# A change to a kernel

A Trainium2 kernel in Tile for eight cores. Each change is traced through the code before it is run; then its result is given, and at the end why.

## The inputs

From the reference program:

~~~python
kernel_name = 'mk_xattn_ffn_d1_seqx_r4_da4cec'
~~~

The reference program's inputs, by name, type and shape, before any split over the cores:

~~~text
x: bfloat16 [16, 100, 256]
ctx_1024: bfloat16 [16, 361, 256]
L0_xattn_Wq: bfloat16 [256, 256]
L0_xattn_bq: bfloat16 [256]
L0_xattn_Wk: bfloat16 [256, 256]
L0_xattn_bk: bfloat16 [256]
L0_xattn_Wv: bfloat16 [256, 256]
L0_xattn_bv: bfloat16 [256]
L0_xattn_Wo: bfloat16 [256, 256]
L0_xattn_bo: bfloat16 [256]
L0_ffn_gate_w: bfloat16 [32, 256]
L0_ffn_gate_bias: bfloat16 [32]
L0_ffn_w_gate: bfloat16 [32, 128, 256]
L0_ffn_w_up: bfloat16 [32, 128, 256]
L0_ffn_w_down: bfloat16 [32, 256, 128]
L0_ffn_sh_gate: bfloat16 [256, 256]
L0_ffn_sh_up: bfloat16 [256, 256]
L0_ffn_sh_down: bfloat16 [256, 256]
~~~

## The kernel

This version passes the check below.

~~~python
import concourse.bass as bass
import concourse.tile as tile
from concourse import mybir
from concourse.libnrt import get_dma_mask_from_physical, logical_to_physical_core_id
F32 = mybir.dt.float32
BF = mybir.dt.bfloat16
FH = mybir.dt.float16
ACT = mybir.ActivationFunctionType
ALU = mybir.AluOpType
AX = mybir.AxisListType
ALL = [list(range(8))]
ENG = mybir.EngineType
NEG = -1e30
T = 100
NE = 4
def input_shard_spec():
    eight = ("core_a", "core_b", "hbm")
    return {
        "x": (eight, None, None),
        "ctx_1024": (eight, None, None),
        "L0_ffn_w_gate": (eight, None, None),
        "L0_ffn_w_up": (eight, None, None),
        "L0_ffn_w_down": (eight, None, None),
    }
def kernel(tc, ins, outs):
    nc = tc.nc
    out = outs[0]
    V, S, G, PE, SP = nc.vector, nc.scalar, nc.gpsimd, nc.tensor, nc.sync
    with tc.tile_pool(name="cst", bufs=1) as cst, \
            tc.tile_pool(name="wk", bufs=2) as wk, \
            tc.tile_pool(name="ex", bufs=9) as exp_, \
            tc.tile_pool(name="psA", bufs=4, space=bass.MemoryType.PSUM) as psA, \
            tc.tile_pool(name="psB", bufs=2, space=bass.MemoryType.PSUM) as psB, \
            tc.tile_pool(name="psY", bufs=2, space=bass.MemoryType.PSUM) as psY, \
            tc.manual_schedule(engines={ENG.PE, ENG.DVE, ENG.Activation, ENG.Pool, ENG.SP}):
        def bank(pool, dt=F32):
            return pool.tile([128, 512 if dt == F32 else 1024], dt, name="bank")
        steps = []
        def at(t, fn, *args):
            steps.append((t, len(steps), fn, args))
        def load(eng, name, shape, src):
            t = cst.tile(shape, BF, name=name)
            eng.dma_start(out=t[:], in_=src)
            return t
        W = {n: ins["L0_" + n] for n in ("xattn_Wq", "xattn_Wk", "xattn_Wv", "xattn_Wo", "xattn_bq", "xattn_bk",
                                         "xattn_bv", "xattn_bo", "ffn_gate_w", "ffn_gate_bias", "ffn_w_gate",
                                         "ffn_w_up", "ffn_w_down", "ffn_sh_gate", "ffn_sh_up", "ffn_sh_down")}
        bqk = cst.tile([128, 2, 2], BF, name="bqk")
        xt = load(SP, "xt", [T, 2, 256], ins["x"][:, :, :].rearrange("b t d -> t b d"))
        cx = load(S, "cx", [T, 2, 256], ins["ctx_1024"][:, 0:T, :].rearrange("b t d -> t b d"))
        wkk = load(SP, "wkk", [128, 2, 256], W["xattn_Wk"][:, :].rearrange("(c p) n -> p c n", p=128))
        S.dma_start(out=bqk[:, :, 1], in_=W["xattn_bk"][:].rearrange("(c p) -> p c", p=128))
        wq = load(SP, "wq", [128, 2, 256], W["xattn_Wq"][:, :].rearrange("(c p) n -> p c n", p=128))
        S.dma_start(out=bqk[:, :, 0], in_=W["xattn_bq"][:].rearrange("(c p) -> p c", p=128))
        wng = load(SP, "wng", [128, NE, 256], W["ffn_w_gate"][:, :, :].rearrange("e i h -> i e h"))
        wnu = load(SP, "wnu", [128, NE, 256], W["ffn_w_up"][:, :, :].rearrange("e i h -> i e h"))
        wnd = load(SP, "wnd", [128, NE, 2, 128], W["ffn_w_down"][:, :, :].rearrange("e (p c) i -> p e c i", c=2))
        wv = load(SP, "wv", [128, 2, 256], W["xattn_Wv"][:, :].rearrange("(c p) n -> p c n", p=128))
        bvb = load(SP, "bvb", [T, 256], W["xattn_bv"][:].unsqueeze(0).to_broadcast([T, 256]))
        wo = load(SP, "wo", [128, 2, 256], W["xattn_Wo"][:, :].rearrange("(c p) n -> p c n", p=128))
        bob = load(SP, "bob", [T, 256], W["xattn_bo"][:].unsqueeze(0).to_broadcast([T, 256]))
        gwn = load(SP, "gwn", [32, 256], W["ffn_gate_w"][:, :])
        gbb = load(SP, "gbb", [T, 32], W["ffn_gate_bias"][:].unsqueeze(0).to_broadcast([T, 32]))
        sng = load(SP, "sng", [128, 2, 256], W["ffn_sh_gate"][:, :].rearrange("(s i) h -> i s h", i=128))
        snu = load(SP, "snu", [128, 2, 256], W["ffn_sh_up"][:, :].rearrange("(s i) h -> i s h", i=128))
        snd = load(SP, "snd", [128, 2, 256], W["ffn_sh_down"][:, :].rearrange("(p c) i -> p c i", c=2))
        idf = cst.tile([128, 128], F32, name="idf")
        V.memset(idf[:], 0.0)
        mkq = cst.tile([T, T], BF, name="mkq")
        V.memset(mkq[:], 0.0)
        mkk = cst.tile([T, T], BF, name="mkk")
        V.memset(mkk[:], 0.0)
        half = cst.tile([T, 2], F32, name="half")
        V.memset(half[:], -0.5)
        warm = cst.tile([T, 2], F32, name="warm")
        S.activation(out=warm[:], in_=half[:], func=ACT.Exp)
        G.affine_select(out=idf[:], in_=idf[:], compare_op=ALU.not_equal, fill=1.0, base=0,
                        pattern=[[-1, 128]], channel_multiplier=1)
        G.affine_select(out=mkq[:], in_=mkq[:], compare_op=ALU.is_ge, fill=NEG, base=0,
                        pattern=[[-1, T]], channel_multiplier=1)
        G.affine_select(out=mkk[:], in_=mkk[:], compare_op=ALU.is_ge, fill=NEG, base=0,
                        pattern=[[1, T]], channel_multiplier=-1)
        one = cst.tile([128, 2], F32, name="one")
        V.memset(one[:, 0:1], 0.0)
        V.memset(one[:, 1:2], 1.0)
        for j in range(4):
            V.memset(one[32 * j:32 * j + 16, 0:1], 1.0)
            V.memset(one[32 * j:32 * j + 16, 1:2], 0.0)
        oneq = cst.tile([128, 2], F32, name="oneq")
        V.tensor_scalar(out=oneq[:], in0=one[:], scalar1=0.25, scalar2=None, op0=ALU.mult)
        mst = [cst.tile([T, 2, 272], FH, name=f"mst{b}") for b in range(2)]
        cmb = [cst.tile([T, 128], FH, name=f"cmb{b}") for b in range(2)]
        gsp = [cst.tile([T, 12], F32, name=f"gsp{b}") for b in range(2)]
        tog = [cst.tile([T, 8], F32, name=f"tog{b}") for b in range(2)]
        V.memset(mst[0][:], 0.0)
        idb = cst.tile([128, 128], BF, name="idb")
        V.tensor_copy(out=idb[:], in_=idf[:])
        idh = cst.tile([128, 128], FH, name="idh")
        V.tensor_copy(out=idh[:], in_=idf[:])
        va = cst.tile([T, 2, 16, 17], FH, name="va")
        bkf = cst.tile([128, 2, 2], F32, name="bkf")
        bqp = cst.tile([128, 2, 2], F32, name="bqp")
        def more_constants():
            G.memset(va[:, :, :, 16:17], 1.0)
            G.memset(mst[1][:], 0.0)
            for b in range(2):
                G.memset(cmb[b][:], 0.0)
                G.memset(gsp[b][:], -1e30)
        def biases():
            for p in range(2):
                V.tensor_scalar(out=bkf[:, :, p], in0=bqk[:, :, 1], scalar1=1.0, scalar2=one[:, p:p + 1],
                                op0=ALU.add, op1=ALU.mult)
            V.tensor_scalar(out=bkf[:], in0=bkf[:], scalar1=-1.0, scalar2=None, op0=ALU.add)
            for p in range(2):
                V.tensor_scalar(out=bqp[:, :, p], in0=bqk[:, :, 0], scalar1=oneq[:, p:p + 1], scalar2=None,
                                op0=ALU.mult)
        def normalise(t, dst, src):
            st = wk.tile([T, 6], F32, name="st")
            mv = wk.tile([T, 2], F32, name="mv")
            ve = wk.tile([T, 1], F32, name="ve")
            rs = wk.tile([T, 1], F32, name="rs")
            at(t, lambda: V.bn_stats(out=st[:], in_=src))
            at(t + .40, lambda: V.bn_aggr(out=mv[:], in_=st[:]))
            at(t + .54, lambda: V.tensor_scalar(out=ve[:], in0=mv[:, 1:2], scalar1=1e-5, scalar2=None, op0=ALU.add))
            at(t + .75, lambda: G.tensor_tensor(out=rs[:], in0=ve[:], in1=half[:, 0:1], op=ALU.pow))
            at(t + 1.40, lambda: V.tensor_scalar(out=dst, in0=src, scalar1=mv[:, 0:1], scalar2=rs[:],
                                                 op0=ALU.subtract, op1=ALU.mult))
        xn = cst.tile([T, 2, 256], FH, name="xn")
        xnT = [cst.tile([128, 2, T], FH, name=f"xnT{b}") for b in range(2)]
        qq = [cst.tile([128, 2, 2, T], FH, name=f"qq{b}") for b in range(2)]
        kk = [cst.tile([128, 2, 2, T], FH, name=f"kk{p}") for p in range(2)]
        ctT = cst.tile([128, 2, 200], BF, name="ctT")
        def ctx_transposed():
            ps = bank(psY, BF)
            for c in range(2):
                for b in range(2):
                    PE.transpose(out=ps[:, c * 200 + b * T:c * 200 + (b + 1) * T],
                                 in_=cx[:, b, 128 * c:128 * c + 128], identity=idb[0:T, 0:T])
            S.copy(out=ctT[:].rearrange("p c t -> p (c t)"), in_=ps[:, 0:400])
        def masked(m, dst, src, mul, add):
            if m == 0:
                V.tensor_scalar(out=dst, in0=src, scalar1=mul, scalar2=add, op0=ALU.mult, op1=ALU.add)
            else:
                S.activation(out=dst, in_=src, func=ACT.Identity, scale=mul, bias=add)
        def keys(t, m):
            box = []
            def mm():
                box.append(bank(psY))
                for c in range(2):
                    PE.matmul(box[0][:, 0:200], wkk[:, c, 128 * m:128 * m + 128], ctT[:, c, :],
                              start=c == 0, stop=c == 1)
            def evac(p):
                masked(m, kk[p][:, m].rearrange("p b k -> p (b k)"), box[0][:, 0:200],
                       one[:, p:p + 1], bkf[:, m, p:p + 1])
            at(t, mm)
            for p in range(2):
                at(t + .7 + .4 * p, evac, p)
        def x_transposed(b):
            ps = bank(psB, FH)
            for c in range(2):
                PE.transpose(out=ps[:, T * c:T * c + T], in_=xn[:, b, 128 * c:128 * c + 128],
                             identity=idh[0:T, 0:T])
            V.tensor_copy(out=xnT[b][:].rearrange("p c t -> p (c t)"), in_=ps[:, 0:200])
        def queries(t, b, m, dt=.6):
            box = []
            def mm():
                box.append(bank(psB))
                for c in range(2):
                    PE.matmul(box[0][:, 0:T], wq[:, c, 128 * m:128 * m + 128], xnT[b][:, c, :],
                              start=c == 0, stop=c == 1)
            def evac(p):
                masked(m, qq[b][:, p, m, :], box[0][:, 0:T], oneq[:, p:p + 1], bqp[:, m, p:p + 1])
            at(t, mm)
            for p in range(2):
                at(t + dt + .3 * p, evac, p)
        mine = [cst.tile([128, 768], BF, name=f"mine{k}") for k in range(NE)]
        wall = [cst.tile([128, 8, 768], BF, name=f"wall{k}") for k in range(NE)]
        wsh = cst.tile([128, 2, 768], BF, name="wsh")
        every = [cst.tile([T, 7, 256], BF, name=f"every{b}") for b in range(2)]
        ob = [cst.tile([T, 256], BF, name=f"ob{b}") for b in range(2)]
        def transpose6(t, dst, g, u, d, eng, gap=(0, 0, 0)):
            box = []
            def pair(n, two):
                if not box:
                    box.append(bank(psY, BF))
                for i, src in enumerate(two):
                    PE.transpose(out=box[0][:, 256 * n + 128 * i:256 * n + 128 * i + 128], in_=src, identity=idb[:])
            def copy():
                if eng is S:
                    S.copy(out=dst, in_=box[0][:, 0:768])
                else:
                    V.tensor_copy(out=dst, in_=box[0][:, 0:768])
            at(t + gap[0], pair, 0, (g[:, 0:128], g[:, 128:256]))
            at(t + gap[1], pair, 1, (u[:, 0:128], u[:, 128:256]))
            at(t + gap[2], pair, 2, d)
            at(t + gap[2] + .45, copy)
        def send(k):
            cc.remote_dma_broadcast_einops(wall[k][:], mine[k][:], remote_sem=cc.sems[k], repeat="R p f -> S p R f")
        x1 = cst.tile([T, 2, 256], F32, name="x1")
        h32 = cst.tile([T, 2, 256], F32, name="h32")
        hT = cst.tile([128, 2, 2, T], FH, name="hT")
        hTf = cst.tile([128, 2, 2, T], F32, name="hTf")
        xb = cst.tile([T, 2, 256], F32, name="xb")
        gwT = cst.tile([128, 2, 32], F32, name="gwT")
        cT = [cst.tile([128, T], FH, name=f"cT{b}") for b in range(2)]
        mq4 = mkq[:].unsqueeze(1).to_broadcast([T, 4, T])
        mk4 = mkk[:].unsqueeze(1).to_broadcast([T, 4, T])
        def attend(b, t1, tm1, tmax, t2, tm2, t3):
            ps1 = [None] * 4
            ps2 = [None] * 4
            q2 = wk.tile([128, 2, 2, T], FH, name="q2")
            pt = wk.tile([T, 4, 400], FH, name="pt")
            def view(ps):
                return ps[0:T, 0:400].rearrange("q (p c k) -> q p c k", p=2, c=2)
            def masks(ps, j, m4):
                ps[j] = bank(psA)
                PE.matmul(ps[j][0:T, 0:400].rearrange("q (s k) -> q s k", s=4), idb[0:T, 0:T], m4,
                          start=True, stop=False)
            def scores1(p, c):
                for j in range(4):
                    r = slice(32 * j, 32 * j + 32)
                    PE.matmul(view(ps1[j])[:, p, c, :], qq[b][r, p, c, :], kk[p][r, c, b, :],
                              start=False, stop=p == 1 and c == 1)
            def rowmax(j):
                V.tensor_reduce(
                    out=mst[b][:, :, 0:256].rearrange("q p (c x) -> q p c x", c=2)[:, :, :, 32 * j + 16],
                    in_=view(ps1[j]), axis=AX.X, op=ALU.max)
            def maxT():
                box["pm"] = bank(psB)
                pm = box["pm"]
                for p in range(2):
                    for c in range(2):
                        s = 2 * p + c
                        PE.matmul(pm[:, T * s:T * s + T],
                                  mst[b][:, p, 16 * p + 128 * c:16 * p + 128 * c + 128],
                                  idh[0:T, 0:T], start=True, stop=True)
            def addmax():
                pm = box["pm"]
                V.tensor_tensor(out=q2[:].rearrange("x p c q -> x (p c q)"),
                                in0=qq[b][:].rearrange("x p c q -> x (p c q)"), in1=pm[:, 0:400], op=ALU.add)
            def scores2(p, c):
                for j in range(4):
                    r = slice(32 * j, 32 * j + 32)
                    PE.matmul(view(ps2[j])[:, p, c, :], kk[p][r, c, b, :], q2[r, p, c, :],
                              start=False, stop=p == 1 and c == 1)
            def expo(j):
                S.activation(out=pt[:, j, :], in_=ps2[j][0:T, 0:400], func=ACT.Exp)
            box = {}
            for j in range(4):
                at(tm1[j], masks, ps1, j, mq4)
                at(tmax[j], rowmax, j)
                at(tm2[j], masks, ps2, j, mk4)
                at(t2 + 1.3 + .39 * j, expo, j)
            for p in range(2):
                for c in range(2):
                    at(t1 + .05 * (2 * p + c), scores1, p, c)
                    at(t2 + 1.05 + .05 * (2 * p + c), scores2, p, c)
            at(t2, maxT)
            at(t2 + .5, addmax)
            rz = wk.tile([T, 16], F32, name="rz")
            on = wk.tile([T, 256], FH, name="on")
            oT = wk.tile([128, 2, T], FH, name="oT")
            def values(j):
                if j == 0:
                    box["po"] = bank(psB)
                for p in range(2):
                    for c in range(2):
                        s, h = 2 * p + c, 8 * c + 2 * j + p
                        PE.matmul(box["po"][0:T, 17 * h:17 * h + 17], pt[:, j, T * s:T * s + T], va[:, b, h, :],
                                  start=True, stop=True)
            def norm_o():
                pv = box["po"][0:T, 0:272].rearrange("q (h d) -> q h d", d=17)
                V.reciprocal(out=rz[:], in_=pv[:, :, 16])
                V.tensor_tensor(out=on[:].rearrange("q (h d) -> q h d", d=16), in0=pv[:, :, 0:16],
                                in1=rz[:].unsqueeze(2).to_broadcast([T, 16, 16]), op=ALU.mult)
            def oTs():
                ps = bank(psB, FH)
                for c in range(2):
                    PE.transpose(out=ps[:, T * c:T * c + T], in_=on[:, 128 * c:128 * c + 128],
                                 identity=idh[0:T, 0:T])
                V.tensor_copy(out=oT[:].rearrange("p c t -> p (c t)"), in_=ps[:, 0:200])
            def project_o():
                pw = bank(psB)
                for c in range(2):
                    PE.matmul(pw[0:T, 0:256], oT[:, c, :], wo[:, c, :], start=c == 0, stop=c == 1)
                V.tensor_tensor(out=x1[:, b, :], in0=pw[0:T, 0:256], in1=xb[:, b, :], op=ALU.add)
            def hTs():
                ps = bank(psB)
                for c in range(2):
                    PE.transpose(out=ps[:, T * c:T * c + T], in_=h32[:, b, 128 * c:128 * c + 128],
                                 identity=idf[0:T, 0:T])
                S.copy(out=hT[:, b].rearrange("x c t -> x (c t)"), in_=ps[:, 0:200])
                V.tensor_copy(out=hTf[:, b].rearrange("x c t -> x (c t)"), in_=ps[:, 0:200])
            for j in range(4):
                at(t2 + 1.8 + .39 * j, values, j)
            at(t3, norm_o)
            at(t3 + .75, oTs)
            at(t3 + 1.2, project_o)
            normalise(t3 + 1.9, h32[:, b, :], x1[:, b, :])
            at(t3 + 3.7, hTs)
            route(b, t3 + 4.4)
        def project_v(b):
            G.tensor_tensor(out=xb[:, b, :], in0=xt[:, b, :], in1=bob[:], op=ALU.add)
            ps = bank(psB)
            for c in range(2):
                PE.matmul(ps[0:T, 0:256], ctT[:, c, T * b:T * b + T], wv[:, c, :], start=c == 0, stop=c == 1)
            V.tensor_tensor(out=va[:, b, :, 0:16], in0=ps[0:T, 0:256].rearrange("k (h d) -> k h d", d=16),
                            in1=bvb[:].rearrange("k (h d) -> k h d", d=16), op=ALU.add)
        def gate_transposed():
            ps = bank(psB, BF)
            for c in range(2):
                PE.transpose(out=ps[:, 32 * c:32 * c + 32], in_=gwn[:, 128 * c:128 * c + 128],
                             identity=idb[0:32, 0:32])
            V.tensor_copy(out=gwT[:].rearrange("p c e -> p (c e)"), in_=ps[:, 0:64])
        def route(b, t):
            ex = wk.tile([T, 32], F32, name="ex")
            sc = wk.tile([T, 32], F32, name="sc")
            sb = wk.tile([T, 32], F32, name="sb")
            q4 = sb[:].rearrange("t (g m) -> t g m", m=4)
            hl = wk.tile([T, 2, 8, 2], F32, name="hl")
            m1 = wk.tile([T, 2, 8], F32, name="m1")
            m2 = wk.tile([T, 8], F32, name="m2")
            gm = wk.tile([T, 12], F32, name="gm")
            ma = wk.tile([T, 32], F32, name="ma")
            toe = wk.tile([T, 8], F32, name="toe")
            mr = wk.tile([T, 32], F32, name="mr")
            w = wk.tile([T, 32], F32, name="w")
            wsum = wk.tile([T, 1], F32, name="wsum")
            def logits():
                pl = bank(psB)
                for c in range(2):
                    PE.matmul(pl[0:T, 0:32], hTf[:, b, c, :], gwT[:, c, :], start=c == 0, stop=c == 1)
                S.activation(out=ex[:], in_=pl[0:T, 0:32], func=ACT.Exp, scale=-1.0)
            def transposed():
                ps = bank(psB, FH)
                PE.transpose(out=ps[:, 0:T], in_=cmb[b][:], identity=idh[0:T, 0:T])
                V.tensor_copy(out=cT[b][:], in_=ps[:, 0:T])
            at(t, logits)
            chain = (
                lambda: V.tensor_scalar(out=ex[:], in0=ex[:], scalar1=1.0, scalar2=None, op0=ALU.add),
                lambda: V.reciprocal(out=sc[:], in_=ex[:]),
                lambda: V.tensor_tensor(out=sb[:], in0=sc[:], in1=gbb[:], op=ALU.add),
                lambda: V.tensor_tensor(out=hl[:, 0], in0=q4[:, :, 0:2], in1=q4[:, :, 2:4], op=ALU.max),
                lambda: V.tensor_tensor(out=hl[:, 1], in0=q4[:, :, 0:2], in1=q4[:, :, 2:4], op=ALU.min),
                lambda: V.tensor_tensor(out=m1[:], in0=hl[:, :, :, 0], in1=hl[:, :, :, 1], op=ALU.max),
                lambda: V.tensor_tensor(out=m2[:], in0=hl[:, 0, :, 0], in1=hl[:, 0, :, 1], op=ALU.min),
                lambda: V.tensor_tensor(out=m2[:], in0=m2[:], in1=m1[:, 1], op=ALU.max),
                lambda: V.tensor_tensor(out=gsp[b][:, 0:8], in0=m1[:, 0], in1=m2[:], op=ALU.add),
                lambda: V.max(out=tog[b][:], in_=gsp[b][:, 0:8]),
                lambda: V.memset(tog[b][:, 4:8], -1e30),
                lambda: V.match_replace(out=gm[:], in_to_replace=tog[b][:], in_values=gsp[b][:], imm_value=-2e30),
                lambda: V.scalar_tensor_tensor(out=ma[:].rearrange("t (g m) -> t g m", m=4),
                                               in0=gm[:, 0:8].unsqueeze(2).to_broadcast([T, 8, 4]), scalar=-1e29,
                                               in1=q4, op0=ALU.is_le, op1=ALU.mult),
                lambda: V.max(out=toe[:], in_=ma[:]),
                lambda: V.match_replace(out=mr[:], in_to_replace=toe[:], in_values=ma[:], imm_value=-1e30),
                lambda: V.scalar_tensor_tensor(out=w[:], in0=mr[:], scalar=-1e29, in1=sc[:],
                                               op0=ALU.is_le, op1=ALU.mult, accum_out=wsum[:]),
                lambda: V.tensor_scalar(out=wsum[:], in0=wsum[:], scalar1=1e-20, scalar2=None, op0=ALU.add),
                lambda: V.reciprocal(out=wsum[:], in_=wsum[:]),
                lambda: V.tensor_scalar(out=cmb[b][:, 0:32], in0=w[:], scalar1=wsum[:], scalar2=1.25,
                                        op0=ALU.mult, op1=ALU.mult),
            )
            for i, fn in enumerate(chain):
                at(t + .75 + .22 * i, fn)
            at(t + .8 + .22 * len(chain), transposed)
        yy = [None, None]
        a1s = {}
        def weights(n):
            if n == 0:
                return None, [wsh[:, s, :] for s in range(2)]
            k, m = divmod(n - 1, 2)
            rs = range(4 * m, 4 * m + 4)
            return [4 * r + k for r in rs], [wall[k][:, r, :] for r in rs]
        def up(b, n):
            es, wts = weights(n)
            nt = len(wts) * T
            pg = bank(psA)
            pu = bank(psA)
            th = exp_.tile([128, 400], FH, name="th")
            us = exp_.tile([128, 400], FH, name="us")
            gs = exp_.tile([128, 400], FH, name="gs")
            a1 = exp_.tile([128, 400], FH, name="a1")
            a1s[b, n] = a1
            for o, ps in ((0, pg), (256, pu)):
                for i, w_ in enumerate(wts):
                    for c in range(2):
                        PE.matmul(ps[:, T * i:T * i + T], w_[:, o + 128 * c:o + 128 * c + 128], hT[:, b, c, :],
                                  start=c == 0, stop=c == 1)
            S.activation(out=th[:, 0:nt], in_=pg[:, 0:nt], func=ACT.Tanh, scale=0.5)
            S.mul(out=us[:, 0:nt], in_=pu[:, 0:nt], mul=0.5 if es is None else 1.0)
            V.scalar_tensor_tensor(out=gs[:, 0:nt], in0=th[:, 0:nt], scalar=1.0, in1=pg[:, 0:nt],
                                   op0=ALU.add, op1=ALU.mult)
            V.tensor_tensor(out=a1[:, 0:nt], in0=gs[:, 0:nt], in1=us[:, 0:nt], op=ALU.mult)
        def scale(b, n):
            es, wts = weights(n)
            if es is None:
                return
            pc = bank(psB)
            for i, e in enumerate(es):
                PE.matmul(pc[:, T * i:T * i + T], idh[:, e:e + 1].to_broadcast([128, 128]), cT[b][:],
                          start=True, stop=True)
            cs = exp_.tile([128, 400], FH, name="cs")
            S.copy(out=cs[:], in_=pc[:, 0:400])
            act = exp_.tile([128, 400], FH, name="act")
            (V if b == 1 and n > 5 else G).tensor_tensor(out=act[:], in0=a1s[b, n][:], in1=cs[:], op=ALU.mult)
            a1s[b, n] = act
        def down(b, n):
            es, wts = weights(n)
            if n == 0:
                yy[b] = bank(psY)
            act = a1s[b, n]
            for i, w_ in enumerate(wts):
                for c in range(2):
                    PE.matmul(yy[b][:, T * c:T * c + T], w_[:, 512 + 128 * c:512 + 128 * c + 128],
                              act[:, T * i:T * i + T], start=n == 0 and i == 0 and c == 0,
                              stop=n == 8 and i == 3 and c == 1)
        def finish(b):
            yT = wk.tile([128, 2, T], FH, name="yT")
            V.tensor_copy(out=yT[:].rearrange("p c t -> p (c t)"), in_=yy[b][:, 0:200])
            ps = bank(psB, FH)
            for c in range(2):
                PE.transpose(out=ps[0:T, 128 * c:128 * c + 128], in_=yT[:, c, :], identity=idh[:])
            V.tensor_tensor(out=ob[b][:].rearrange("t (h c) -> t c h", c=2),
                            in0=ps[0:T, 0:256].rearrange("t (c h) -> t c h", c=2),
                            in1=x1[:, b, :].rearrange("t (h c) -> t c h", c=2), op=ALU.add)
        ov = out[:, :, :].rearrange("(r b) t h -> t r b h", r=8)
        def gather(b):
            for arm in tc.SwitchCoreId([mybir.EngineType.Pool, mybir.EngineType.SP], n=128):
                rank = arm.logical % 8
                phys = [logical_to_physical_core_id(arm.logical - rank + r) for r in range(8)]
                mask = [get_dma_mask_from_physical(phys[r], phys[0]) for r in range(8)]
                if rank:
                    cc.remote_dma(every[b][:, rank - 1, :], ob[b][:], remote_sem=cc.sems[NE + b],
                                  pid=phys[0] % 8, routing_id=arm.pa.rid, dma_engine_mask=mask[rank])
                else:
                    SP.dma_start(out=ov[:, 0, b, :], in_=ob[b][:])
                    cc.wait_inc(cc.sems[NE + b], sum(bin(m).count("1") for m in mask[1:]), acquire=[every[b][:]])
                    SP.dma_start(out=ov[:, 1:8, b, :], in_=every[b][:])
        normalise(10.9, xn[:, 0, :], xt[:, 0, :])
        normalise(11.25, xn[:, 1, :], xt[:, 1, :])
        at(11.5, ctx_transposed)
        at(12.1, biases)
        at(12.6, more_constants)
        keys(12.45, 0)
        at(12.7, x_transposed, 0)
        keys(12.9, 1)
        queries(13.4, 0, 0)
        queries(13.5, 0, 1)
        for k in range(NE):
            transpose6((14.05, 15.4, 16.4, 17.3)[k], mine[k][:], wng[:, k, :], wnu[:, k, :],
                       (wnd[:, k, 0, :], wnd[:, k, 1, :]), S, ((0, .25, .8), (0, 0, 0), (0, 0, 0), (0, 0, 0))[k])
            at((15.9, 16.9, 17.6, 18.3)[k], send, k)
        at(17.0, x_transposed, 1)
        queries(17.75, 1, 0, 1.0)
        queries(17.8, 1, 1, .5)
        at(19.0, project_v, 0)
        at(20.9, project_v, 1)
        for s in range(2):
            transpose6(21.4 + .7 * s, wsh[:, s, :], sng[:, s, :], snu[:, s, :],
                       (snd[:, 0, 128 * s:128 * s + 128], snd[:, 1, 128 * s:128 * s + 128]), S)
        at(21.3, gate_transposed)
        attend(0, 15.0, (10.8, 10.9, 11.9, 12.0), (15.3, 15.8, 16.3, 16.8), 17.4, (16.0, 16.5, 17.0, 17.3), 21.0)
        attend(1, 21.0, (19.4, 19.8, 20.2, 20.6), (21.6, 22.1, 23.0, 24.3), 24.8, (22.2, 22.7, 23.6, 24.8), 28.3)
        seq = [(up, 0, 0), (up, 0, 1), (up, 0, 2), (up, 0, 3), (up, 0, 4), (down, 0, 0)]
        for n in range(1, 5):
            seq += [(scale, 0, n), (up, 0, n + 4), (down, 0, n)]
        seq += [(up, 1, 0), (down, 1, 0)]
        for n in range(5, 9):
            seq += [(scale, 0, n), (up, 1, n - 4), (down, 0, n)]
        seq += [(finish, 0), (gather, 0)]
        for n in range(1, 5):
            seq += [(scale, 1, n), (up, 1, n + 4), (down, 1, n)]
        seq += [(scale, 1, 5), (scale, 1, 6)]
        for n in range(5, 9):
            seq += [(down, 1, n)] + ([(scale, 1, n + 2)] if n < 7 else [])
        seq += [(finish, 1), (gather, 1)]
        cost = {up: .82, scale: .2, down: .41, finish: .2, gather: 0}
        t = 26.4
        for fn, *args in seq:
            at(t, fn, *args)
            t += cost[fn]
        with tc.collective(replica_groups=ALL, shared_outs=[w[:] for w in wall + every], sems=NE + 2) as cc:
            for k, (_, _, fn, args) in enumerate(sorted(steps, key=lambda s: s[:2])):
                fn(*args)
                if fn is send and args[0] == NE - 1:
                    for k in range(NE):
                        cc.wait_inc(cc.sems[k], 16, acquire=[wall[k][:]])
~~~

## The check

Each version is built for the chip and then run in the instruction-level simulator with its race detector on. The run must end, and the outputs must be finite and agree with the reference within bounds. A version can fail by a data race, a semaphore race, a deadlock, NaN or inf, wrong values, a read of memory that it has not written, or a refusal by the build. The simulator fills memory that was never written with NaN and refuses most reads of bytes that still belong to an earlier tile. Tile gives a tile its slot at its first write; tiles of one tag take their slots in the order in which the code first writes them, while other ready work may be reordered; a deadlock over slots is found when the kernel is built. The race detector takes semaphore waits and drains, with what follows from them, as order. Queue order serves between TensorE's matmuls and transposes, except in the row-tile case below; on another engine it does not order a compute instruction's write after an earlier compute instruction's read, whatever the distance. It also counts as data races, when nothing orders them, two engines on one PSUM bank and 32-partition quadrant, reads included; two matmuls from different row tiles of one tiling mode into one bank and quadrant; and two Pool instructions in which different Q7 cores both read or both write the same 16 partitions, the cores being counted from each operand's start partition. A wait on an engine's compute instruction covers its earlier compute instructions. Most reads of SBUF or PSUM bytes last written under another tensor's name are refused, padding included.

## Change 1, to the kernel above

~~~diff
--- before.py
+++ after.py
@@ -1,3 +1,4 @@
+import heapq
 import concourse.bass as bass
 import concourse.tile as tile
 from concourse import mybir
@@ -38,6 +39,7 @@
         steps = []
         def at(t, fn, *args):
             steps.append((t, len(steps), fn, args))
+        later = at
         def load(eng, name, shape, src):
             t = cst.tile(shape, BF, name=name)
             eng.dma_start(out=t[:], in_=src)
@@ -137,8 +139,8 @@
                     PE.transpose(out=ps[:, c * 200 + b * T:c * 200 + (b + 1) * T],
                                  in_=cx[:, b, 128 * c:128 * c + 128], identity=idb[0:T, 0:T])
             S.copy(out=ctT[:].rearrange("p c t -> p (c t)"), in_=ps[:, 0:400])
-        def masked(m, dst, src, mul, add):
-            if m == 0:
+        def masked(on_vector, dst, src, mul, add):
+            if on_vector:
                 V.tensor_scalar(out=dst, in0=src, scalar1=mul, scalar2=add, op0=ALU.mult, op1=ALU.add)
             else:
                 S.activation(out=dst, in_=src, func=ACT.Identity, scale=mul, bias=add)
@@ -150,7 +152,7 @@
                     PE.matmul(box[0][:, 0:200], wkk[:, c, 128 * m:128 * m + 128], ctT[:, c, :],
                               start=c == 0, stop=c == 1)
             def evac(p):
-                masked(m, kk[p][:, m].rearrange("p b k -> p (b k)"), box[0][:, 0:200],
+                masked(m == 0, kk[p][:, m].rearrange("p b k -> p (b k)"), box[0][:, 0:200],
                        one[:, p:p + 1], bkf[:, m, p:p + 1])
             at(t, mm)
             for p in range(2):
@@ -169,7 +171,7 @@
                     PE.matmul(box[0][:, 0:T], wq[:, c, 128 * m:128 * m + 128], xnT[b][:, c, :],
                               start=c == 0, stop=c == 1)
             def evac(p):
-                masked(m, qq[b][:, p, m, :], box[0][:, 0:T], oneq[:, p:p + 1], bqp[:, m, p:p + 1])
+                masked(m == 0 or b == 1, qq[b][:, p, m, :], box[0][:, 0:T], oneq[:, p:p + 1], bqp[:, m, p:p + 1])
             at(t, mm)
             for p in range(2):
                 at(t + dt + .3 * p, evac, p)
@@ -250,7 +252,7 @@
                 at(tm1[j], masks, ps1, j, mq4)
                 at(tmax[j], rowmax, j)
                 at(tm2[j], masks, ps2, j, mk4)
-                at(t2 + 1.3 + .39 * j, expo, j)
+                at(t2 + 1.5 + .39 * j, expo, j)
             for p in range(2):
                 for c in range(2):
                     at(t1 + .05 * (2 * p + c), scores1, p, c)
@@ -292,20 +294,25 @@
                 S.copy(out=hT[:, b].rearrange("x c t -> x (c t)"), in_=ps[:, 0:200])
                 V.tensor_copy(out=hTf[:, b].rearrange("x c t -> x (c t)"), in_=ps[:, 0:200])
             for j in range(4):
-                at(t2 + 1.8 + .39 * j, values, j)
+                at(t2 + 2.0 + .39 * j, values, j)
             at(t3, norm_o)
-            at(t3 + .75, oTs)
-            at(t3 + 1.2, project_o)
-            normalise(t3 + 1.9, h32[:, b, :], x1[:, b, :])
-            at(t3 + 3.7, hTs)
-            route(b, t3 + 4.4)
-        def project_v(b):
-            G.tensor_tensor(out=xb[:, b, :], in0=xt[:, b, :], in1=bob[:], op=ALU.add)
-            ps = bank(psB)
-            for c in range(2):
-                PE.matmul(ps[0:T, 0:256], ctT[:, c, T * b:T * b + T], wv[:, c, :], start=c == 0, stop=c == 1)
-            V.tensor_tensor(out=va[:, b, :, 0:16], in0=ps[0:T, 0:256].rearrange("k (h d) -> k h d", d=16),
-                            in1=bvb[:].rearrange("k (h d) -> k h d", d=16), op=ALU.add)
+            at(t3 + .7, oTs)
+            at(t3 + 1.3, project_o)
+            normalise(t3 + 2.25, h32[:, b, :], x1[:, b, :])
+            at(t3 + 4.15, hTs)
+            route(b, t3 + 5.3)
+        def project_v(t, b, t_add):
+            box = []
+            def mm():
+                box.append(bank(psB))
+                for c in range(2):
+                    PE.matmul(box[0][0:T, 0:256], ctT[:, c, T * b:T * b + T], wv[:, c, :], start=c == 0, stop=c == 1)
+            def add():
+                V.tensor_tensor(out=va[:, b, :, 0:16], in0=box[0][0:T, 0:256].rearrange("k (h d) -> k h d", d=16),
+                                in1=bvb[:].rearrange("k (h d) -> k h d", d=16), op=ALU.add)
+                G.tensor_tensor(out=xb[:, b, :], in0=xt[:, b, :], in1=bob[:], op=ALU.add)
+            at(t, mm)
+            at(t_add, add)
         def gate_transposed():
             ps = bank(psB, BF)
             for c in range(2):
@@ -387,11 +394,11 @@
                     for c in range(2):
                         PE.matmul(ps[:, T * i:T * i + T], w_[:, o + 128 * c:o + 128 * c + 128], hT[:, b, c, :],
                                   start=c == 0, stop=c == 1)
-            S.activation(out=th[:, 0:nt], in_=pg[:, 0:nt], func=ACT.Tanh, scale=0.5)
-            S.mul(out=us[:, 0:nt], in_=pu[:, 0:nt], mul=0.5 if es is None else 1.0)
-            V.scalar_tensor_tensor(out=gs[:, 0:nt], in0=th[:, 0:nt], scalar=1.0, in1=pg[:, 0:nt],
-                                   op0=ALU.add, op1=ALU.mult)
-            V.tensor_tensor(out=a1[:, 0:nt], in0=gs[:, 0:nt], in1=us[:, 0:nt], op=ALU.mult)
+            later(.5, lambda: S.activation(out=th[:, 0:nt], in_=pg[:, 0:nt], func=ACT.Tanh, scale=0.5))
+            later(.9, lambda: S.mul(out=us[:, 0:nt], in_=pu[:, 0:nt], mul=0.5 if es is None else 1.0))
+            later(1.0, lambda: V.scalar_tensor_tensor(out=gs[:, 0:nt], in0=th[:, 0:nt], scalar=1.0, in1=pg[:, 0:nt],
+                                                      op0=ALU.add, op1=ALU.mult))
+            later(1.4, lambda: V.tensor_tensor(out=a1[:, 0:nt], in0=gs[:, 0:nt], in1=us[:, 0:nt], op=ALU.mult))
         def scale(b, n):
             es, wts = weights(n)
             if es is None:
@@ -401,10 +408,12 @@
                 PE.matmul(pc[:, T * i:T * i + T], idh[:, e:e + 1].to_broadcast([128, 128]), cT[b][:],
                           start=True, stop=True)
             cs = exp_.tile([128, 400], FH, name="cs")
-            S.copy(out=cs[:], in_=pc[:, 0:400])
             act = exp_.tile([128, 400], FH, name="act")
-            (V if b == 1 and n > 5 else G).tensor_tensor(out=act[:], in0=a1s[b, n][:], in1=cs[:], op=ALU.mult)
+            a1 = a1s[b, n]
             a1s[b, n] = act
+            eng = V if b == 1 and n > 6 else G
+            later(.3, lambda: S.copy(out=cs[:], in_=pc[:, 0:400]))
+            later(.7, lambda: eng.tensor_tensor(out=act[:], in0=a1[:], in1=cs[:], op=ALU.mult))
         def down(b, n):
             es, wts = weights(n)
             if n == 0:
@@ -448,41 +457,52 @@
         queries(13.4, 0, 0)
         queries(13.5, 0, 1)
         for k in range(NE):
-            transpose6((14.05, 15.4, 16.4, 17.3)[k], mine[k][:], wng[:, k, :], wnu[:, k, :],
+            transpose6((14.05, 15.9, 16.9, 18.7)[k], mine[k][:], wng[:, k, :], wnu[:, k, :],
                        (wnd[:, k, 0, :], wnd[:, k, 1, :]), S, ((0, .25, .8), (0, 0, 0), (0, 0, 0), (0, 0, 0))[k])
-            at((15.9, 16.9, 17.6, 18.3)[k], send, k)
-        at(17.0, x_transposed, 1)
-        queries(17.75, 1, 0, 1.0)
-        queries(17.8, 1, 1, .5)
-        at(19.0, project_v, 0)
-        at(20.9, project_v, 1)
+            at((16.4, 17.6, 18.6, 19.6)[k], send, k)
+        project_v(16.5, 0, 18.1)
+        at(19.5, x_transposed, 1)
+        queries(20.0, 1, 0, .3)
+        queries(20.05, 1, 1, .9)
+        project_v(21.0, 1, 21.5)
         for s in range(2):
-            transpose6(21.4 + .7 * s, wsh[:, s, :], sng[:, s, :], snu[:, s, :],
+            transpose6(22.5 + .2 * s, wsh[:, s, :], sng[:, s, :], snu[:, s, :],
                        (snd[:, 0, 128 * s:128 * s + 128], snd[:, 1, 128 * s:128 * s + 128]), S)
-        at(21.3, gate_transposed)
-        attend(0, 15.0, (10.8, 10.9, 11.9, 12.0), (15.3, 15.8, 16.3, 16.8), 17.4, (16.0, 16.5, 17.0, 17.3), 21.0)
-        attend(1, 21.0, (19.4, 19.8, 20.2, 20.6), (21.6, 22.1, 23.0, 24.3), 24.8, (22.2, 22.7, 23.6, 24.8), 28.3)
-        seq = [(up, 0, 0), (up, 0, 1), (up, 0, 2), (up, 0, 3), (up, 0, 4), (down, 0, 0)]
-        for n in range(1, 5):
-            seq += [(scale, 0, n), (up, 0, n + 4), (down, 0, n)]
-        seq += [(up, 1, 0), (down, 1, 0)]
-        for n in range(5, 9):
-            seq += [(scale, 0, n), (up, 1, n - 4), (down, 0, n)]
-        seq += [(finish, 0), (gather, 0)]
-        for n in range(1, 5):
-            seq += [(scale, 1, n), (up, 1, n + 4), (down, 1, n)]
-        seq += [(scale, 1, 5), (scale, 1, 6)]
-        for n in range(5, 9):
-            seq += [(down, 1, n)] + ([(scale, 1, n + 2)] if n < 7 else [])
-        seq += [(finish, 1), (gather, 1)]
+        at(23.45, gate_transposed)
+        attend(0, 15.2, (10.8, 10.9, 11.9, 12.0), (16.1, 16.6, 17.1, 17.6), 18.1, (16.7, 17.7, 18.2, 18.3), 21.7)
+        attend(1, 21.75, (20.15, 20.55, 20.95, 21.3), (22.4, 23.0, 24.75, 25.2), 25.7, (22.95, 23.6, 25.3, 25.8),
+               28.9)
+        seq = [[(up, 0, 0)]] + [[(up, 0, n)] for n in range(1, 6)]
+        ups = [(0, 6), (0, 7), (0, 8)] + [(1, n) for n in range(9)]
+        tiles = [(b, n) for b in range(2) for n in range(1, 9)]
+        seq[3].append((down, 0, 0))
+        for i, (b, n) in enumerate(tiles):
+            step = [(scale, b, n)]
+            if i < len(ups):
+                step.append((up, *ups[i]))
+            if i:
+                step.append((down, *tiles[i - 1]))
+            if (b, n) == (1, 1):
+                step += [(finish, 0), (gather, 0), (down, 1, 0)]
+            seq.append(step)
+        seq.append([(down, 1, 8), (finish, 1), (gather, 1)])
         cost = {up: .82, scale: .2, down: .41, finish: .2, gather: 0}
-        t = 26.4
-        for fn, *args in seq:
-            at(t, fn, *args)
-            t += cost[fn]
+        t = 27.4
+        for step in seq:
+            for fn, *args in step:
+                at(t, fn, *args)
+                t += cost[fn]
         with tc.collective(replica_groups=ALL, shared_outs=[w[:] for w in wall + every], sems=NE + 2) as cc:
-            for k, (_, _, fn, args) in enumerate(sorted(steps, key=lambda s: s[:2])):
+            todo = [(t, i, fn, args) for t, i, fn, args in steps]
+            heapq.heapify(todo)
+            count = len(todo)
+            while todo:
+                now, _, fn, args = heapq.heappop(todo)
+                del steps[:]
                 fn(*args)
+                for dt, _, f, a in steps:
+                    heapq.heappush(todo, (now + dt, count, f, a))
+                    count += 1
                 if fn is send and args[0] == NE - 1:
                     for k in range(NE):
                         cc.wait_inc(cc.sems[k], 16, acquire=[wall[k][:]])
~~~

### Trace

1. Hunks in order.
- `import heapq` and `later = at`: names only.
- `masked(on_vector, ...)`: picks the engine for evacuating `kk` and `qq`. For `b == 1` both halves now go to VectorE.
- `attend`: `expo` +.2, `values` +.2, and the tail (`project_o`, `normalise`, `hTs`, `route`) is later. Touches psA, psB, `pt`, `x1`, `h32`.
- `project_v`: split into `mm` and `add`. Touches psB, `va`, `xb`.
- `up`: four readers deferred by `later` (.5, .9, 1.0, 1.4). Touches psA and tags th, us, gs, a1.
- `scale`: the copy is deferred by .3 and the multiply by .7. Touches psB and tags cs, act.
- The times, the `seq` builder and the main loop (a heap that adds `now + dt`).

2. Heap loop. `todo` is a fresh list, and `del steps[:]` empties the list that `at` appends to. After each `fn(*args)`, the new entries are pushed with `now + dt` and a unique `count`, so functions are never compared. The lambdas capture locals of one call of `up` or `scale`, and `a1 = a1s[b, n]` is saved before `a1s[b, n] = act`. The mechanism is sound. Deferred work is therefore written into the program at start + dt, and every consumer must come later than that in the heap.

3. `masked`. Operands are PSUM source, `[P,1]` fp32 scalars and an FH SBUF destination, on VectorE. The Trainium skill's VectorE page allows such per-partition scalars, and there is only one PSUM tensor input. The evacuations for b=1 come at 20.3, 20.6, 20.95 and 21.25; `scores1` of b=1 starts at 21.75. This closes.

4. psA, four slots. For b=0, `masks` of the second round at 16.7, 17.7, 18.2, 18.3 follow `rowmax` at 16.1, 16.6, 17.1, 17.6. `expo` for b=0 is at 19.6, 19.99, 20.38, 20.77, ahead of the b=1 masks at 20.15, 20.55, 20.95, 21.3. For b=1, `rowmax` at 22.4, 23.0, 24.75, 25.2 precedes 22.95, 23.6, 25.3, 25.8.
`up(0, 0)` at 27.4 takes two banks, while `expo` for b=1 comes at 27.2, 27.59, 27.98, 28.37. Its `pu` needs the bank freed by the `expo` at 27.59, written after it. Is that a cycle? That `expo` needs only `scores2` (26.75 to 26.9), already earlier on TensorE, and ScalarE has nothing in between that needs `up(0, 0)`, whose tanh is at 27.9. No cycle. Later ups are .82 or more apart and free their banks by +1.0, before the second next one at +1.64.

5. psB, two slots. `queries(1,0)` at 20.0, `queries(1,1)` at 20.05 and `values(0)` at 20.1 crowd the tag. The third needs the evacuations at 20.3 and 20.6, which depend only on the `mm` at 20.0. `project_v` b=1 at 21.0 needs 20.95 and 21.25, again dependent only on earlier TensorE work. `oTs` at 22.4 follows `norm_o` at 21.7. `scale(0,1)` at 32.73 copies at 33.03, before `hTs` of b=1 at 33.05. No cycle appears.

6. `project_v` and sends. `va` b=0 is written at 18.1 and read at 20.1; b=1 at 21.5 and 27.7. `xb` b=0 is written at 18.1 and read at 23.0. `mine[k]` copies fall at 15.3, 16.35, 17.35, 19.15; sends at 16.4, 17.6, 18.6, 19.6. All are written before being read.

7. `route`. b=0 starts at 27.0, so `cT[0]` comes at 27.0 + .8 + 4.18 = 31.98, before `scale(0,1)` at 32.73. b=1 starts at 34.2 and `cT[1]` comes at 39.18, before `scale(1,1)`. This closes.

8. `seq` times. First trips: `up(0,0)` 27.4, `up(0,1)` 28.22, `up(0,2)` 29.04, `up(0,3)` 29.86, `down(0,0)` 30.68, `up(0,4)` 31.09, `up(0,5)` 31.91, `scale(0,1)` 32.73, `up(0,6)` 32.93. `a1` for (0,0) is written at 28.8, before 30.68.
Middle: i=1 is `scale(0,2)` 33.75, `up(0,7)` 33.95, `down(0,1)` 34.77; act (0,1) was written at 33.43. A trip with an `up` costs 1.43, so i=7 starts at 42.33 and i=8 at 43.76. With `finish` and `down(1,0)` added, i=9 starts at 45.80, i=11 at 48.66 and i=12 at 50.09. The `a1` of `up(1,8)` (48.86) arrives at 50.26, well before the last scale.

9. Last trips have no `up`: `.2 + .41 = .61` each. i=12: scale(1,5) at 50.09, act written 50.79, and `down(1,5)` at 50.90. i=13: scale(1,6) at 50.70, act 51.40, and down 51.51. i=14: scale(1,7) at 51.31, act 52.01, and down 52.12. The margin is .11, because the next trip's scale adds .2 before the down.

10. i=15: `scale(1,8)` at 51.92, `down(1,7)` at 52.12, ending at 52.53. The final step is `[(down, 1, 8), (finish, 1), (gather, 1)]`, with no scale before its down. So `down(1,8)` is popped at 52.53, while the deferred multiply `later(.7, ...)` is keyed 51.92 + .7 = 52.62. Is something else writing `act` first? `a1s[1, 8]` already names the new `act` tile, and its only writer is that lambda. The copy into `cs` at 52.22 does not touch it. Rounding cannot close a gap of .09.
The four tile pairs of `act[:, T * i:T * i + T]` are thus read by TensorE in a program where that tile has no write yet. Dependencies are taken from the traced order, so no wait brings the write ahead of the read; at best the write is ordered behind it. A tile receives its slot at its first write, so at the read the tile has none of its own data, and any bytes there belong to an earlier `act` tile or to nobody.

11. `exp_` with nine slots: 18 `a1` tiles, where index 17 reuses index 8's slot, whose reader is the scale(0,8) multiply at 43.03, before 50.26. `yy[1]` is first written at 45.39, after the wsh banks were copied out. No further fault.

12. Ranking: steps 2 to 9 and 11 close. Step 10 is certain on every schedule, since the order is fixed by the numbers in the code: the last `down` reads its `act` tile before any instruction writes it. The forecast is a refused read of unwritten tile data; a plain builder complaint about the missing write is the next possibility, and NaN from unwritten bytes another.

Verdict before the run: it reads memory that it has not written, or goes out of bounds (chance of passing: 4 in 100).

### Result

The version read memory that it had not written, or went out of bounds.

~~~text
concourse.bass_interp.WorkerFailure: Worker process crashed during simulation: 1 (exit code 1), 2 (exit code 1), 3 (exit code 1), 4 (exit code 1), 5 (exit code 1), 6 (exit code 1), 7 (exit code 1), 8 (exit code 1)
Worker 1 raised RuntimeError: Attempt to read data for sbuf tensor act_1545 (id: 226) accessed memory that's potentially conflicting with
- act_1064 (line 411, id: 183)
(The other workers' errors are in this exception's `raised`, and on stderr.)
~~~

## Trying a fix

Step 10 found this: `act_1545` is the tile of `scale(1, 8)`, which `down(1, 8)` reads at 52.53, before its multiply at 52.62. `act_1064` is likely the `act` tile nine earlier, that of (0, 7), whose slot it shares. The read must come after 52.62.

~~~diff
--- before.py
+++ after.py
@@ -490,4 +490,6 @@
         t = 27.4
         for step in seq:
+            if step is seq[-1]:
+                t += .3
             for fn, *args in step:
                 at(t, fn, *args)
~~~

The last `down` moves to 52.83, after the multiply at 52.62, so its tile has a slot and a writer to wait for. `finish` and `gather` for b=1 follow it, and no other entry moves. The other late multiplies, at 51.40 and 52.01, already precede their readers at 51.51 and 52.12. No tile or bank is added. What remains is a fault that the crash hid, such as a race reported later or wrong values. Chance of passing: 88 in 100.

The patched version passed the check.

The run confirms that moving the last step past the multiply is enough; the patched version was not run on a chip. The patch cures the fault: only that multiply lies between the old and new keys of the final `down`, so no other order in the program changes. It keeps every deferral of the change and gives up no overlap that the code allowed. Shortening `later(.7, ...)` in `scale` to .5 would also put the write first, but moves every multiply's key.

## Why change 1 failed

The check's text decides the case: Tile gives a tile its slot at its first write, and most reads of bytes that still belong to an earlier tile are refused, this one among them. Before the change, `scale` issued its copy and its multiply within its own call, so any `down` placed after it in `seq` found its tile written, whatever the time keys.

A chip would be harmed too (not run): the Trainium skill's architecture overview says that the engines run in parallel and synchronise only through semaphores, and no wait holds these matmuls until the multiply is done, so they could multiply stale data.

The trace in hindsight. The forecast was right, and step 10 decided it; its numbers recount the same. The result settles what step 10 left between an earlier `act` tile and nobody: the bytes belonged to an earlier `act` tile. It also settles step 12's alternatives, a builder complaint or NaN, since the build went through and the read itself was refused. Step 9's margin of .11 for the three downs before it recounts correctly, which is why only the last one fails. The trace named no second fault, and the pass of the patched version showed none.

To carry over. When a change defers a write of a tile to a later key in a hand-timed program, compare that key with the key of every consumer of what it writes, above all in the last trip, where the padding work of a following trip is missing.
